# A change to a kernel

A Trainium2 kernel in Tile for eight cores. Each change is traced through the code before it is run; then its result is given, and at the end why.

## The inputs

From the reference program:

~~~python
kernel_name = 'mk_macaron_d2_jaxref_r4_cdb059'
~~~

The reference program's inputs, by name, type and shape, before any split over the cores:

~~~text
L0_attn_emb: bfloat16 [8, 512, 256]
L0_attn_W1: bfloat16 [256, 256]
L0_attn_W2: bfloat16 [256, 256]
L0_attn_W3: bfloat16 [256, 256]
L0_attn_Wo: bfloat16 [256, 256]
L0_ffn_gate_w: bfloat16 [2, 256]
L0_ffn_w1: bfloat16 [2, 256, 1024]
L0_ffn_b1: bfloat16 [2, 1024]
L0_ffn_w2: bfloat16 [2, 1024, 256]
L0_ffn_b2: bfloat16 [2, 256]
L0_ffn_sw1: bfloat16 [256, 1024]
L0_ffn_sb1: bfloat16 [1024]
L0_ffn_sw2: bfloat16 [1024, 256]
L0_ffn_sb2: bfloat16 [256]
L1_attn_Wq: bfloat16 [256, 1024]
L1_attn_Wk: bfloat16 [256, 256]
L1_attn_Wv: bfloat16 [256, 256]
L1_attn_Wo: bfloat16 [1024, 256]
L1_ffn_w_gate: bfloat16 [704, 256]
L1_ffn_w_up: bfloat16 [704, 256]
L1_ffn_w_down: bfloat16 [256, 704]
~~~

## The kernel

This version passes the check below.

~~~python
import math
import numpy as np
import ml_dtypes
import concourse.bass as bass
import concourse.tile as tile
from concourse import mybir
BF = mybir.dt.bfloat16
F32 = mybir.dt.float32
U16 = mybir.dt.uint16
U32 = mybir.dt.uint32
I32 = mybir.dt.int32
ALU = mybir.AluOpType
ACTF = mybir.ActivationFunctionType
AX = mybir.AxisListType
ALL = ("core_a", "core_b", "hbm")
def input_shard_spec():
    return {
        "L0_attn_emb": (ALL, None, None),
        "L1_ffn_w_down": (ALL, None),
    }
def _consts():
    ident = np.eye(128, dtype=np.float32)
    r0 = np.zeros((128, 128), np.float32)
    for i in range(0, 128, 2):
        r0[i + 1, i] = -1.0
        r0[i, i + 1] = 1.0
    r1 = np.zeros((128, 128), np.float32)
    for h in range(0, 128, 64):
        for i in range(32):
            r1[h + i + 32, h + i] = -1.0
            r1[h + i, h + i + 32] = 1.0
    mats = np.concatenate([ident, r0, r1], axis=1).astype(ml_dtypes.bfloat16)
    inv0 = (1.0 / 10000.0 ** (np.arange(0, 32, 2, dtype=np.float32) / np.float32(32))).astype(np.float32)
    t0 = (np.arange(64)[None, :] * 8 + np.arange(8)[:, None]).astype(np.float32)
    f0 = np.repeat(inv0, 2)[:, None, None] * t0[None]
    f0 = np.tile(f0.reshape(32, 512), (4, 1)).astype(np.float32)
    inv1 = (1.0 / 10000.0 ** (np.arange(0, 64, 2, dtype=np.float32) / np.float32(64))).astype(np.float32)
    f1 = np.concatenate([inv1, inv1])[:, None] * np.arange(512, dtype=np.float32)[None]
    f1 = np.tile(f1, (2, 1)).astype(np.float32)
    tabs = np.concatenate([np.cos(f0), np.sin(f0), np.cos(f1), np.sin(f1)], axis=1).astype(ml_dtypes.bfloat16)
    return mats, tabs
class K:
    pass
def kernel(tc: tile.TileContext, ins: dict, outs: list) -> None:
    nc = tc.nc
    from contextlib import ExitStack
    with ExitStack() as ctx:
        _build(ctx, tc, nc, ins, outs)
def _build(ctx, tc, nc, ins, outs):
    P = 128
    out = outs[0]
    cst = ctx.enter_context(tc.tile_pool(name="cst", bufs=1))
    wk = ctx.enter_context(tc.tile_pool(name="wk", bufs=2))
    sm = ctx.enter_context(tc.tile_pool(name="sm", bufs=4))
    ps = ctx.enter_context(tc.psum_pool(name="ps", bufs=1))
    phase = {"first": True}
    SLOTS = {
        "hp": (0, 1, 3),
        "ac": (3, 1, 1),
        "sb": (4, 1, 4),
        "hq": (0, 1, 3),
        "ad": (3, 1, 1),
        "se": (0, 2, 1),
        "st": (0, 2, 2),
        "fc": (0, 1, 2),
        "fd": (2, 1, 2),
        "sf": (0, 1, 2),
        "pr": (2, 1, 2),
        "acc": (4, 1, 2),
        "fa": (4, 1, 2),
        "fb": (6, 1, 2),
    }
    def bank(tag, shape=(512,), dtype=F32):
        b, _, n = SLOTS[tag]
        return ps.tile([P, *shape], dtype, name=tag, tag=tag, bufs=n, offset=b * 2048)
    def acc(tag="acc"):
        return bank("sb" if phase["first"] else tag)
    def trp(cols, tag="acc"):
        return bank("sb" if phase["first"] else tag, (cols * 2 // 2,), BF)
    mats_np, tabs_np = _consts()
    mats_d = nc.inline_tensor(mats_np, name="c_mats")
    tabs_d = nc.inline_tensor(tabs_np, name="c_tabs")
    pid = nc.sync.partition_id()
    blk = tc.block(schedule_with_timeline_sim=True)
    blk.__enter__()
    xb16 = cst.tile([P, 4, 256], BF, name="xb16")
    xv = ins["L0_attn_emb"][0, :, :].rearrange("(t p) e -> p t e", p=P)
    nc.sync.dma_start(xb16[:, 0:2, :], xv[:, 0:2, :])
    gw = cst.tile([P, 2, 256], BF, name="gw")
    nc.scalar.dma_start(gw[:], ins["L0_ffn_gate_w"][:, :].partition_broadcast(P))
    mats = cst.tile([P, 384], BF, name="mats")
    nc.scalar.dma_start(mats[:], mats_d[:, :])
    ident = mats[:, 0:128]
    nc.sync.dma_start(xb16[:, 2:4, :], xv[:, 2:4, :])
    bias_r = cst.tile([24, 128], BF, name="bias_r")
    nc.scalar.dma_start(bias_r[0:16, :], ins["L0_ffn_b1"][:, :].rearrange("e (j p) -> (e j) p", p=P))
    nc.scalar.dma_start(bias_r[16:24, :], ins["L0_ffn_sb1"][:].rearrange("(j p) -> j p", p=P))
    b2r = cst.tile([3, 256], BF, name="b2r")
    nc.scalar.dma_start(b2r[0:2, :], ins["L0_ffn_b2"][:, :])
    nc.scalar.dma_start(b2r[2:3, :], ins["L0_ffn_sb2"][:].rearrange("(o n) -> o n", o=1))
    w1 = []
    w2 = []
    for e in range(3):
        a = cst.tile([P, 2, 1024], BF, name=f"w1_{e}")
        b = cst.tile([P, 8, 256], BF, name=f"w2_{e}")
        src1 = ins["L0_ffn_sw1"][:, :] if e == 2 else ins["L0_ffn_w1"][e, :, :]
        src2 = ins["L0_ffn_sw2"][:, :] if e == 2 else ins["L0_ffn_w2"][e, :, :]
        w1.append((a, src1))
        w2.append((b, src2))
    for e in (2, 0, 1):
        nc.sync.dma_start(w1[e][0][:], w1[e][1].rearrange("(k p) n -> p k n", p=P))
        nc.sync.dma_start(w2[e][0][:], w2[e][1].rearrange("(j p) n -> p j n", p=P))
    w1 = [a for a, _ in w1]
    w2 = [a for a, _ in w2]
    gu_raw = cst.tile([88, 2, 256], BF, name="gu_raw")
    for i, nm in enumerate(("L1_ffn_w_gate", "L1_ffn_w_up")):
        v = ins[nm][:, :].rearrange("(b j) k -> j b k", j=16)
        for jj in range(2):
            nc.sync.dma_start(
                gu_raw[jj * 44 : (jj + 1) * 44, i, :], v[bass.ds(pid * 2 + jj, 1), :, :].rearrange("o b k -> (o b) k")
            )
    dn_raw = cst.tile([32, 704], BF, name="dn_raw")
    nc.sync.dma_start(dn_raw[:], ins["L1_ffn_w_down"][:, :])
    tabs = cst.tile([P, 4, 512], BF, name="tabs")
    nc.sync.dma_start(tabs[:], tabs_d[:, :].rearrange("p (a f) -> p a f", a=4))
    wa_raw = cst.tile([P, 4, 2, 256], BF, name="wa_raw", tag="every", bufs=2)
    for i, nm in enumerate(("L0_attn_W1", "L0_attn_W2", "L0_attn_W3", "L0_attn_Wo")):
        nc.sync.dma_start(wa_raw[:, i, :, :], ins[nm][:, :].rearrange("(m p) e -> p m e", p=P))
    wq_raw = cst.tile([P, 2, 1024], BF, name="wq_raw", tag="every", bufs=2)
    nc.sync.dma_start(wq_raw[:], ins["L1_attn_Wq"][:, :].rearrange("(k p) n -> p k n", p=P))
    wkv = cst.tile([P, 2, 2, 256], BF, name="wkv")
    nc.sync.dma_start(wkv[:, :, 0, :], ins["L1_attn_Wk"][:, :].rearrange("(k p) n -> p k n", p=P))
    nc.sync.dma_start(wkv[:, :, 1, :], ins["L1_attn_Wv"][:, :].rearrange("(k p) n -> p k n", p=P))
    wo1 = cst.tile([P, 8, 256], BF, name="wo1")
    nc.sync.dma_start(wo1[:], ins["L1_attn_Wo"][:, :].rearrange("(c p) n -> p c n", p=P))
    X = [cst.tile([P, 256], F32, name=f"X{t}") for t in range(4)]
    mhalf = cst.tile([P, 2], F32, name="mhalf")
    nc.gpsimd.memset(mhalf[:], -0.5)
    ones = cst.tile([P, 128], BF, name="ones")
    nc.vector.memset(ones[:], 1.0)
    gd = cst.tile([P, 256], F32, name="gd")
    nc.vector.tensor_sub(gd[:], gw[:, 1, :], gw[:, 0, :])
    bt = trp(32)
    nc.tensor.transpose(bt[:, 0:24], bias_r[:], ident[0:24, 0:24])
    bias = cst.tile([P, 24], F32, name="bias")
    nc.vector.tensor_copy(bias[:], bt[:, 0:24])
    wq = cst.tile([P, 2, 1024], BF, name="wq")
    wo_pm = cst.tile([P, 2, 256], BF, name="wo_pm")
    def ln_stats(src):
        st = sm.tile([P, 6], F32, name="st")
        nc.vector.bn_stats(st[:], src)
        mv = sm.tile([P, 2], F32, name="mv")
        nc.vector.bn_aggr(mv[:], st[:])
        ve = sm.tile([P, 1], F32, name="ve")
        nc.gpsimd.tensor_scalar(ve[:], mv[:, 1:2], 1e-5, None, ALU.add)
        rs = sm.tile([P, 1], F32, name="rs")
        nc.gpsimd.tensor_tensor(rs[:], ve[:], mhalf[:, 0:1], ALU.pow)
        return mv, rs
    def normed(src, dst, mv, rs, act=False):
        if act:
            nb = sm.tile([P, 1], F32, name="nb")
            nc.vector.scalar_tensor_tensor(nb[:], mv[:, 0:1], -1.0, rs[:], ALU.mult, ALU.mult)
            nc.scalar.activation(dst, src, ACTF.Identity, bias=nb[:], scale=rs[:])
            return
        nc.vector.tensor_scalar(dst, src, mv[:, 0:1], rs[:], ALU.subtract, ALU.mult)
    flip = [0]
    def evac(dst, src):
        flip[0] ^= 1
        if flip[0]:
            nc.vector.tensor_copy(dst, src)
        else:
            nc.scalar.copy(dst, src)
    den = cst.tile([P, 96], F32, name="den")
    flags = cst.tile([P, 8, 2], BF, name="flags")
    def guard_send():
        lo = sm.tile([P, 96], BF, name="lo", bufs=1)
        nc.gpsimd.tensor_scalar(lo[:], den[:], 1e-30, None, ALU.is_le)
        hi = sm.tile([P, 96], BF, name="hi", bufs=1)
        nc.gpsimd.tensor_scalar(hi[:], den[:], 1e30, None, ALU.is_lt)
        bad = sm.tile([P, 96], BF, name="bad", bufs=1)
        nc.gpsimd.tensor_tensor(bad[:], hi[:], lo[:], ALU.subtract)
        a = acc()
        nc.tensor.matmul(a[:, 0:96], lhsT=ones[:], rhs=bad[:], start=True, stop=True)
        low = sm.tile([P, 1], F32, name="low", bufs=1)
        nc.vector.tensor_reduce(low[:], a[:, 0:96], axis=AX.X, op=ALU.min)
        fl = sm.tile([P, 2], BF, name="fl", bufs=1)
        nc.vector.tensor_scalar(fl[:], low[:].to_broadcast([P, 2]), -1.0, 128.0, ALU.mult, ALU.add)
        with tc.collective(replica_groups=[list(range(8))], shared_outs=[flags[:]], sems=1) as cc:
            (recv,) = cc.sems
            inc = cc.remote_dma_broadcast_einops(flags[:], fl[:], remote_sem=recv, repeat="R p f -> S p R f")
            cc.wait_inc(recv, inc, acquire=[flags[:]])
    def guard_value():
        m = sm.tile([1, 1], I32, name="anybad", bufs=1)
        nc.vector.tensor_reduce(m[:], flags[0:1, :, :], axis=AX.XY, op=ALU.max)
        return nc.values_load(m[0:1, 0:1], min_val=0, max_val=128)
    def true_max_exp(dst, lhsT, rhs, scale):
        sp = acc("sb" if phase["first"] else "sf")
        w = 512 // len(rhs)
        for i, r in enumerate(rhs):
            nc.tensor.matmul(sp[:, w * i : w * i + w], lhsT=lhsT, rhs=r, start=True, stop=True)
        mx = sm.tile([P, 1], F32, name="mx")
        nc.vector.tensor_reduce(mx[:], sp[:], axis=AX.X, op=ALU.max)
        nm = sm.tile([P, 1], F32, name="nm")
        nc.vector.tensor_scalar(nm[:], mx[:], -scale, None, ALU.mult)
        e = wk.tile([P, 512], BF, name="esafe", tag="A")
        nc.scalar.activation(e[:], sp[:], ACTF.Exp, bias=nm[:], scale=scale)
        tp = trp(512)
        for kt in range(4):
            nc.tensor.transpose(tp[:, kt * 128 : (kt + 1) * 128], e[:, kt * 128 : (kt + 1) * 128], ident)
        nc.scalar.copy(dst, tp[:].rearrange("p (k q) -> p k q", k=4))
    def ffn0_prep(tiles, hold, first):
        nt = len(tiles)
        xTs = wk.tile([P, 2, nt * 128], BF, name=f"xTs{nt}")
        xTe = wk.tile([P, 2, 2, nt * 128], BF, name=f"xTe{nt}")
        hold.append((xTe, xTs))
        src = [xb16[:, t, :] if first else X[t][:] for t in tiles]
        lns = [ln_stats(s) for s in src]
        yield "D", 0.45 * nt, 1.1
        xns = []
        for q in range(nt):
            mv, rs = lns[q]
            xn = wk.tile([P, 3, 256], BF, name="xn3", bufs=3)
            normed(src[q], xn[:, 2, :], mv, rs)
            xns.append(xn)
            tp = trp(256, "hq")
            for k in range(2):
                nc.tensor.transpose(tp[:, k * 128 : (k + 1) * 128], xn[:, 2, k * 128 : (k + 1) * 128], ident)
            nc.scalar.copy(xTs[:, :, q * 128 : (q + 1) * 128], tp[:].rearrange("p (k t) -> p k t", k=2))
            yield "D", 0.35, 0.1
        for q in range(nt):
            mv, rs = lns[q]
            xn = xns[q]
            junk = wk.tile([P, 256], F32, name="junk", bufs=1)
            g = sm.tile([P, 1], F32, name="g")
            nc.vector.scalar_tensor_tensor(
                junk[:], src[q], mv[:, 0:1], gd[:], ALU.subtract, ALU.mult, accum_out=g[:]
            )
            m1 = sm.tile([P, 1], F32, name="m1")
            nc.vector.tensor_scalar(m1[:], g[:], 0.0, None, ALU.is_gt)
            nc.vector.tensor_scalar(xn[:, 1, :], xn[:, 2, :], m1[:], None, ALU.mult)
            nc.vector.tensor_sub(xn[:, 0, :], xn[:, 2, :], xn[:, 1, :])
            yield "D", 0.9, 0.2
            tp = trp(512, "hq")
            for e in range(2):
                for k in range(2):
                    nc.tensor.transpose(
                        tp[:, (e * 2 + k) * 128 : (e * 2 + k + 1) * 128], xn[:, e, k * 128 : (k + 1) * 128], ident
                    )
            nc.vector.tensor_copy(
                xTe[:, :, :, q * 128 : (q + 1) * 128], tp[:].rearrange("p (e k t) -> p e k t", e=2, k=2)
            )
            yield "D", 0.35, 0.1
    def ffn0_main(tiles, hold, first, dve):
        xTe, xTs = hold[0]
        nt = len(tiles)
        ac = bank("ac" if phase["first"] else "ad")
        nc.tensor.matmul(
            ac[:, 0 : nt * 256],
            lhsT=ones[0:3, :],
            rhs=b2r[:, :].unsqueeze(1).to_broadcast([3, nt, 256]),
            start=True,
            stop=False,
        )
        todo = []
        def second(item):
            n, e, j, hT = item
            for q in range(nt):
                nc.tensor.matmul(
                    ac[:, q * 256 : (q + 1) * 256],
                    lhsT=hT[:, q * 128 : (q + 1) * 128],
                    rhs=w2[e][:, j, :],
                    start=False,
                    stop=(n == 23 and q == nt - 1),
                )
        w = nt * 128
        for n in range(24):
            e, j = (2, 0, 1)[n // 8], n % 8
            hp = bank("hp" if phase["first"] else "hq")
            for k in range(2):
                nc.tensor.matmul(
                    hp[:, 0:w],
                    lhsT=w1[e][:, k, j * 128 : (j + 1) * 128],
                    rhs=xTs[:, k, :] if e == 2 else xTe[:, e, k, :],
                    start=(k == 0),
                    stop=(k == 1),
                )
            hT = wk.tile([P, w], BF, name=f"hT{nt}", bufs=6)
            bc = bias[:, e * 8 + j : e * 8 + j + 1]
            if n % dve != dve - 1:
                nc.scalar.activation(hT[:], hp[:, 0:w], ACTF.Relu, bias=bc)
            else:
                nc.vector.tensor_scalar(hT[:], hp[:, 0:w], bc, 0.0, ALU.add, ALU.max)
            todo.append((n, e, j, hT))
            if len(todo) > (3 if nt == 2 else 5):
                second(todo.pop(0))
            yield "P", 0.27 * nt, 0.0
        while todo:
            second(todo.pop(0))
        yield "P", 0.5, 0.4
        for q in range(nt):
            t = tiles[q]
            src = xb16[:, t, :] if first else X[t][:]
            nc.vector.scalar_tensor_tensor(X[t][:], ac[:, q * 256 : (q + 1) * 256], 0.5, src, ALU.mult, ALU.add)
        yield "D", 0.35 * nt, 0.15
    waT = cst.tile([P, 3, 2, 256], BF, name="waT")
    woT = cst.tile([P, 2, 256], BF, name="woT")
    def attn0_weights():
        for m in range(2):
            nc.gpsimd.tensor_copy(
                wo_pm[:, m, :].rearrange("p (q s) -> p q s", q=8),
                wa_raw[:, 3, m, :].rearrange("p (s q) -> p q s", q=8),
            )
        for k in range(2):
            for cp in range(2):
                nc.gpsimd.tensor_copy(
                    wq[:, k, cp * 512 : (cp + 1) * 512].rearrange("p (g e d) -> p g e d", g=4, e=2),
                    wq_raw[:, k, cp * 512 : (cp + 1) * 512].rearrange("p (e g d) -> p g e d", e=2, g=4),
                )
        for i in range(3):
            tp = trp(512, "acc")
            for m in range(2):
                for k in range(2):
                    nc.tensor.transpose(
                        tp[:, k * 256 + m * 128 : k * 256 + (m + 1) * 128],
                        wa_raw[:, i, m, k * 128 : (k + 1) * 128],
                        ident,
                    )
            evac(waT[:, i, :, :], tp[:].rearrange("p (k n) -> p k n", k=2))
            yield 2.0
        tp = trp(512, "acc")
        for m in range(2):
            for kc in range(2):
                nc.tensor.transpose(
                    tp[:, kc * 256 + m * 128 : kc * 256 + (m + 1) * 128],
                    wo_pm[:, m, kc * 128 : (kc + 1) * 128],
                    ident,
                )
        evac(woT[:], tp[:].rearrange("p (k n) -> p k n", k=2))
        yield 0.5
    o0 = cst.tile([P, 4, 256], BF, name="o0")
    def attn0(t, safe=False):
        xT = wk.tile([P, 2, 128], BF, name="xTa")
        mv, rs = ln_stats(X[t][:])
        yield "D", 0.45, 1.1
        xn = wk.tile([P, 256], BF, name="xn1")
        normed(X[t][:], xn[:], mv, rs)
        tp = trp(256)
        for k in range(2):
            nc.tensor.transpose(tp[:, k * 128 : (k + 1) * 128], xn[:, k * 128 : (k + 1) * 128], ident)
        nc.vector.tensor_copy(xT[:], tp[:].rearrange("p (k t) -> p k t", k=2))
        yield "D", 0.6, 0.6
        qk = acc()
        for pb in range(8):
            for k in range(2):
                for w in range(2):
                    for g in range(2):
                        r = 32 * (2 * w + g)
                        nc.tensor.matmul(
                            qk[r : r + 32, pb * 64 : (pb + 1) * 64],
                            lhsT=waT[:, w, k, pb * 32 : (pb + 1) * 32],
                            rhs=xT[:, k, g * 64 : (g + 1) * 64],
                            start=(k == 0),
                            stop=(k == 1),
                            tile_position=(0, r),
                        )
        qkb = wk.tile([P, 512], BF, name="qkb", tag="qkb", bufs=2)
        nc.scalar.copy(qkb[:], qk[:])
        A = wk.tile([P, 512], BF, name="A0", tag="A")
        B = wk.tile([P, 512], BF, name="B0", tag="B")
        nc.vector.tensor_mul(A[:], qkb[:], tabs[:, 0, :])
        nc.vector.tensor_mul(B[:], qkb[:], tabs[:, 1, :])
        yield "P", 0.9, 0.6
        yield "D", 0.7, 0.2
        vp = acc()
        for g in range(2):
            for o in range(2):
                for k in range(2):
                    nc.tensor.matmul(
                        vp[64 * o : 64 * o + 64, g * 128 : (g + 1) * 128],
                        lhsT=xT[:, k, g * 64 : (g + 1) * 64],
                        rhs=waT[:, 2, k, :].rearrange("p (kt o d) -> p o kt d", o=2, d=32)[:, o, :, :],
                        start=(k == 0),
                        stop=(k == 1),
                    )
        v0 = wk.tile([P, 2, 4, 33], BF, name="v0")
        nc.gpsimd.memset(v0[:], 1.0)
        nc.vector.tensor_copy(v0[:, :, :, 0:32], vp[:, 0:256].rearrange("p (g kt d) -> p g kt d", g=2, kt=4))
        yield "P", 0.3, 0.0
        rp = [acc("sb"), acc("sb")]
        for w in range(2):
            m = slice(64 * w, 64 * w + 64)
            nc.tensor.matmul(rp[w][0:64, :], lhsT=ident[:, m], rhs=A[:], start=True, stop=False)
            nc.tensor.matmul(
                rp[w][0:64, :], lhsT=mats[:, 128 + 64 * w : 192 + 64 * w], rhs=B[:], start=False, stop=True
            )
        qkT = wk.tile([64, 2, 512], BF, name="qkT0", bufs=2)
        nc.scalar.copy(
            qkT[:, 0, :].rearrange("p (u b s) -> p b u s", u=2, b=8),
            rp[0][0:64, :].rearrange("p (b u s) -> p b u s", b=8, u=2),
        )
        nc.vector.tensor_copy(qkT[:, 1, :], rp[1][0:64, :])
        yield "P", 1.3, 0.2
        yield "D", 0.9, 0.1
        ex = wk.tile([P, 4, 2, 512], BF, name="ex", tag="ex", bufs=3)
        for g in range(2 if safe else 0):
            for c in range(4):
                true_max_exp(
                    ex[:, :, g, c * 128 : (c + 1) * 128],
                    qkT[32 * g : 32 * g + 32, 0, c * 128 : (c + 1) * 128],
                    [qkT[32 * g : 32 * g + 32, 1, 256 * i : 256 * i + 256] for i in range(2)],
                    1.0 / math.sqrt(8.0),
                )
        for kt in range(0 if safe else 4):
            for g in range(2):
                sp = acc("sb")
                nc.tensor.matmul(
                    sp[:],
                    lhsT=qkT[32 * g : 32 * g + 32, 1, kt * 128 : (kt + 1) * 128],
                    rhs=qkT[32 * g : 32 * g + 32, 0, :],
                    start=True,
                    stop=True,
                )
                nc.scalar.activation(ex[:, kt, g, :], sp[:], ACTF.Exp, scale=1.0 / math.sqrt(8.0))
                yield "A", 0.5, 0.0
        yield 0.3
        ac = acc()
        for g in range(2):
            for c in range(4):
                for kt in range(4):
                    nc.tensor.matmul(
                        ac[:, (c * 2 + g) * 33 : (c * 2 + g + 1) * 33],
                        lhsT=ex[:, kt, g, c * 128 : (c + 1) * 128],
                        rhs=v0[:, g, kt, :],
                        start=(kt == 0),
                        stop=(kt == 3),
                    )
        a = ac[:, 0:264].rearrange("p (c g d) -> p c g d", c=4, g=2)
        rd = den[:, t * 8 : t * 8 + 8].rearrange("p (c g d) -> p c g d", c=4, d=1)
        nc.vector.reciprocal(rd, a[:, :, :, 32:33])
        nc.vector.tensor_mul(
            o0[:, :, t * 64 : t * 64 + 64].rearrange("p c (g d) -> p c g d", g=2),
            a[:, :, :, 0:32],
            rd.to_broadcast([P, 4, 2, 32]),
        )
        yield "P", 0.9, 0.2
        yield "D", 0.5, 0.2
    def attn0_out(u):
        for st in range(2):
            t = u * 2 + st
            f = acc()
            for kc in range(2):
                nc.tensor.matmul(
                    f[:, 0:256],
                    lhsT=woT[:, kc, st * 128 : (st + 1) * 128],
                    rhs=o0[:, u * 2 + kc, :],
                    start=(kc == 0),
                    stop=(kc == 1),
                )
            nc.vector.tensor_add(X[t][:], X[t][:], f[:, 0:256])
        yield 1.0
    def quant_w(dst, src, rows, nb):
        n = nb * 16
        am = sm.tile([P, 44], F32, name="am_w", bufs=2)
        nc.vector.tensor_reduce(am[0:rows, 0:nb], src, axis=AX.X, op=ALU.max, apply_absolute_value=True)
        sc = sm.tile([P, 44], F32, name="sc_w", bufs=2)
        nc.vector.tensor_scalar(sc[0:rows, 0:nb], am[0:rows, 0:nb], 1.0 / 6.0, 1e-12, ALU.mult, ALU.max)
        iv = sm.tile([P, 44], F32, name="iv_w", bufs=2)
        nc.vector.reciprocal(iv[0:rows, 0:nb], sc[0:rows, 0:nb])
        nc.vector.tensor_scalar(iv[0:rows, 0:nb], iv[0:rows, 0:nb], 1.0 - 2.0**-22, None, ALU.mult)
        v = wk.tile([P, 704], F32, name="v_w", bufs=1)
        C = wk.tile([P, 704], F32, name="C_w", bufs=1)
        vv = v[0:rows, 0:n].rearrange("p (b j) -> p b j", j=16)
        cv = C[0:rows, 0:n].rearrange("p (b j) -> p b j", j=16)
        nc.vector.tensor_mul(vv, src, iv[0:rows, 0:nb].unsqueeze(2).to_broadcast([rows, nb, 16]))
        nc.vector.tensor_scalar(
            C[0:rows, 0:n].bitcast(U32), v[0:rows, 0:n].bitcast(U32), 0x7F800000, 0x00400000, ALU.bitwise_and, ALU.bitwise_or
        )
        nc.vector.tensor_scalar(C[0:rows, 0:n], C[0:rows, 0:n], 2.0**22, 1.5 * 2.0**22, ALU.mult, ALU.max)
        nc.vector.tensor_add(v[0:rows, 0:n], v[0:rows, 0:n], C[0:rows, 0:n])
        nc.vector.tensor_sub(v[0:rows, 0:n], v[0:rows, 0:n], C[0:rows, 0:n])
        nc.vector.tensor_mul(dst, vv, sc[0:rows, 0:nb].unsqueeze(2).to_broadcast([rows, nb, 16]))
        yield 3.0
    def quant_a(dst, src, nb, floor=1e-12):
        n = nb * 16
        am = sm.tile([P, 44], F32, name="am")
        nc.vector.tensor_reduce(
            am[:, 0:nb], src.rearrange("p j b -> p b j"), axis=AX.X, op=ALU.max, apply_absolute_value=True
        )
        w = n / 1600
        yield "D", 0.06 + 1.7 * w, 0.13
        sc = sm.tile([P, 44], F32, name="sc")
        nc.vector.tensor_scalar(sc[:, 0:nb], am[:, 0:nb], 1.0 / 6.0, floor, ALU.mult, ALU.max)
        i16 = sm.tile([P, 44], BF, name="i16")
        with nc.allow_low_precision("bf16 reciprocal of the block scale"):
            nc.vector.reciprocal(i16[:, 0:nb], sc[:, 0:nb])
        s16 = sm.tile([P, 44], BF, name="s16")
        nc.gpsimd.tensor_copy(s16[:, 0:nb], sc[:, 0:nb])
        yield "D", 0.2 + 0.5 * w, 0.1
        v = wk.tile([P, 704], BF, name="v_a")
        C = wk.tile([P, 704], BF, name="C_a")
        r = wk.tile([P, 704], BF, name="r_a")
        def jb(x):
            return x[:, 0:n].rearrange("p (j b) -> p j b", j=16)
        def bc(x):
            return x[:, 0:nb].unsqueeze(1).to_broadcast([P, 16, nb])
        nc.vector.tensor_mul(jb(v), src, bc(i16))
        yield "D", 0.06 + 0.86 * w, 0.12
        nc.vector.tensor_scalar(C[:, 0:n].bitcast(U16), v[:, 0:n].bitcast(U16), 0x7F80, 0x0040, ALU.bitwise_and, ALU.bitwise_or)
        yield "D", 0.06 + 0.44 * w, 0.12
        nc.vector.tensor_scalar(C[:, 0:n], C[:, 0:n], 64.0, 96.0, ALU.mult, ALU.max)
        yield "D", 0.06 + 0.44 * w, 0.12
        nc.vector.tensor_add(r[:, 0:n], v[:, 0:n], C[:, 0:n])
        yield "D", 0.06 + 0.86 * w, 0.12
        nc.vector.tensor_sub(r[:, 0:n], r[:, 0:n], C[:, 0:n])
        yield "D", 0.06 + 0.86 * w, 0.12
        nc.vector.tensor_mul(dst, jb(r), bc(s16))
        yield "D", 0.06 + 0.86 * w, 0.2
    NG = 544
    mine = cst.tile([P, NG], BF, name="mine")
    G = cst.tile([P, 8, NG], BF, name="G")
    def fp4_weights():
        nc.gpsimd.memset(mine[:], 0.0)
        guq = cst.tile([88, 2, 256], BF, name="guq")
        for i in range(2):
            yield from quant_w(
                guq[:, i, :].rearrange("p (j b) -> p b j", j=16),
                gu_raw[:, i, :].rearrange("p (b j) -> p b j", j=16),
                88,
                16,
            )
        dnq = cst.tile([32, 704], BF, name="dnq")
        yield from quant_w(
            dnq[:, :].rearrange("p (j b) -> p b j", j=16),
            dn_raw[:, :].rearrange("p (b j) -> p b j", j=16),
            32,
            44,
        )
        tp = trp(544, "acc")
        for i in range(2):
            for k in range(2):
                o = i * 176 + k * 88
                nc.tensor.transpose(tp[:, o : o + 88], guq[:, i, k * 128 : (k + 1) * 128], ident[0:88, 0:88])
        for c in range(6):
            o = 352 + c * 32
            f = min(c * 128, 576)
            nc.tensor.transpose(tp[:, o : o + 32], dnq[:, f : f + 128], ident[0:32, 0:32])
        nc.vector.tensor_copy(mine[:, 0:512], tp[:, 0:512])
        nc.vector.tensor_copy(mine[64:128, 512:544], tp[64:128, 512:544])
        with tc.collective(replica_groups=[list(range(8))], shared_outs=[G[:]], sems=1) as cc:
            (recv,) = cc.sems
            inc = cc.remote_dma_broadcast_einops(G[:], mine[:], remote_sem=recv, repeat="R p f -> S p R f")
            cc.wait_inc(recv, inc, acquire=[G[:]])
        yield 1.0
    def ffn1(t, dst, fa, act=True, gate=None, silu=False):
        mv, rs = ln_stats(X[t][:])
        yield "D", 0.45, 1.1
        xn = wk.tile([P, 256], BF, name="xn4", tag="xn1")
        normed(
            X[t][:].rearrange("p (b j) -> p b j", j=16), xn[:].rearrange("p (j b) -> p b j", j=16), mv, rs, act
        )
        yield "A" if act else "D", 0.45, 0.2
        xq = wk.tile([P, 256], BF, name="xq")
        yield from quant_a(xq[:].rearrange("p (j b) -> p j b", j=16), xn[:].rearrange("p (j b) -> p j b", j=16), 16)
        while gate is not None and gate not in done:
            yield 0.2
        tp = trp(256, fa)
        for k in range(2):
            nc.tensor.transpose(tp[:, k * 128 : (k + 1) * 128], xq[:, k * 128 : (k + 1) * 128], ident)
        xqT = wk.tile([P, 2, 128], BF, name="xqT")
        nc.scalar.copy(xqT[:], tp[:].rearrange("p (k t) -> p k t", k=2))
        yield "P", 0.2, 0.2
        yield "A", 0.3, 0.1
        h = wk.tile([P, 2, 352], BF, name="h1")
        def gate_up(hv, i):
            a = acc(fa)
            for k in range(2):
                nc.tensor.matmul(
                    a[:, 0:352],
                    lhsT=xqT[:, k, :],
                    rhs=G[:, hv * 4 : hv * 4 + 4, i * 176 + k * 88 : i * 176 + (k + 1) * 88],
                    start=(k == 0),
                    stop=(k == 1),
                )
            return a
        for hv in range(2):
            ga = gate_up(hv, 0)
            ua = gate_up(hv, 1)
            yield "P", 1.0, 0.1
            th = wk.tile([P, 352], BF, name="th")
            if silu:
                nc.scalar.activation(th[:], ga[:, 0:352], ACTF.Silu)
            else:
                nc.scalar.activation(th[:], ga[:, 0:352], ACTF.Tanh, scale=0.5)
            if act:
                ub = wk.tile([P, 352], BF, name="ub")
                nc.scalar.copy(ub[:], ua[:, 0:352])
            yield "A", 0.7 if act else 0.35, 0.2
            s = th
            if not silu:
                s = wk.tile([P, 352], BF, name="sg")
                nc.vector.scalar_tensor_tensor(s[:], th[:], 1.0, ga[:, 0:352], ALU.add, ALU.mult)
                yield "D", 0.43, 0.1
            nc.vector.tensor_mul(h[:, hv, :], s[:], ub[:] if act else ua[:, 0:352])
            yield "D", 0.25 if act else 0.43, 0.1
        yield 0.05
        hq = wk.tile([P, 704], BF, name="hq")
        yield from quant_a(hq[:].rearrange("p (j b) -> p j b", j=16), h[:].rearrange("p a (j b) -> p (a j) b", j=8), 44, 1e-12 if silu else 2e-12)
        tp = trp(768, fa)
        for c in range(6):
            f = min(c * 128, 576)
            nc.tensor.transpose(tp[:, c * 128 : (c + 1) * 128], hq[:, f : f + 128], ident)
        hT = wk.tile([P, 6, 128], BF, name="hqT")
        nc.scalar.copy(hT[:], tp[:].rearrange("p (c t) -> p c t", c=6))
        yield "P", 0.6, 0.2
        yield "A", 0.7, 0.2
        a = acc(fa)
        for c in range(6):
            nc.tensor.matmul(
                a[:, 0:256],
                lhsT=hT[:, c, :],
                rhs=G[:, :, 352 + c * 32 : 352 + (c + 1) * 32],
                start=(c == 0),
                stop=(c == 5),
            )
        yield "P", 1.0, 0.2
        nc.vector.scalar_tensor_tensor(dst, a[:, 0:256], 0.5 if silu else 0.25, X[t][:], ALU.mult, ALU.add)
        yield "D", 0.35, 0.15
    qTt = [cst.tile([P, 8, 128], BF, name=f"qT{t}") for t in range(4)]
    kTt = [cst.tile([P, 2, 128], BF, name=f"kT{t}") for t in range(4)]
    v1t = [cst.tile([P, 4, 65], BF, name=f"v1_{t}") for t in range(4)]
    xT1t = [None] * 4
    PRE = ("pr", "pr", "fa", "fb")
    def rotate1(t, dst, A, B, n, copy):
        rp = acc(PRE[t])
        nc.tensor.matmul(rp[:, 0 : n * 128], lhsT=ident, rhs=A, start=True, stop=False)
        nc.tensor.matmul(rp[:, 0 : n * 128], lhsT=mats[:, 256:384], rhs=B, start=False, stop=True)
        copy(dst, rp[:, 0 : n * 128].rearrange("p (m t) -> p m t", m=n))
    def attn1_keys(t):
        copy = nc.scalar.copy if t < 2 else nc.vector.tensor_copy
        eng = "A" if t < 2 else "D"
        nc.gpsimd.memset(v1t[t][:], 1.0)
        xT1 = xT1t[t] = wk.tile([P, 2, 128], BF, name="xT1", bufs=4)
        ts = slice(t * 128, t * 128 + 128)
        mv, rs = ln_stats(X[t][:])
        yield "D", 0.45, 1.2
        xn = wk.tile([P, 256], BF, name="xn1")
        normed(X[t][:], xn[:], mv, rs, t < 2)
        tp = trp(256, PRE[t])
        for k in range(2):
            nc.tensor.transpose(tp[:, k * 128 : (k + 1) * 128], xn[:, k * 128 : (k + 1) * 128], ident)
        copy(xT1[:], tp[:].rearrange("p (k t) -> p k t", k=2))
        yield eng, 0.5, 0.4
        yield eng, 0.3, 0.2
        kp = acc(PRE[t])
        for m in range(2):
            for k in range(2):
                nc.tensor.matmul(
                    kp[:, m * 128 : (m + 1) * 128],
                    lhsT=wkv[:, k, 0, m * 128 : (m + 1) * 128],
                    rhs=xT1[:, k, :],
                    start=(k == 0),
                    stop=(k == 1),
                )
        kb = wk.tile([P, 2, 128], BF, name="kb")
        copy(kb[:], kp[:, 0:256].rearrange("p (m t) -> p m t", m=2))
        kA = wk.tile([P, 2, 128], BF, name="kA")
        kB = wk.tile([P, 2, 128], BF, name="kB")
        nc.vector.tensor_mul(kA[:], kb[:], tabs[:, 2, ts].unsqueeze(1).to_broadcast([P, 2, 128]))
        nc.vector.tensor_mul(kB[:], kb[:], tabs[:, 3, ts].unsqueeze(1).to_broadcast([P, 2, 128]))
        yield "P", 0.5, 0.1
        yield eng, 0.3, 0.1
        yield "D", 0.4, 0.1
        rotate1(t, kTt[t][:], kA[:], kB[:], 2, copy)
        yield "P", 0.3, 0.1
        vp = acc(PRE[t])
        for k in range(2):
            nc.tensor.matmul(vp[:, 0:256], lhsT=xT1[:, k, :], rhs=wkv[:, k, 1, :], start=(k == 0), stop=(k == 1))
        copy(v1t[t][:, :, 0:64], vp[:, 0:256].rearrange("p (c d) -> p c d", c=4))
        yield eng, 0.6, 0.1
    def attn1_queries(t):
        copy = nc.scalar.copy if t < 2 else nc.vector.tensor_copy
        xT1 = xT1t[t]
        ts = slice(t * 128, t * 128 + 128)
        qb = wk.tile([P, 8, 128], BF, name="qb", tag="qb", bufs=1)
        for h in range(0, 8, 4):
            qp = acc(PRE[t])
            qv = qp[:].rearrange("p (m t) -> p m t", m=4)
            for m in range(4):
                for k in range(2):
                    nc.tensor.matmul(
                        qv[:, m, :],
                        lhsT=wq[:, k, (h + m) * 128 : (h + m + 1) * 128],
                        rhs=xT1[:, k, :],
                        start=(k == 0),
                        stop=(k == 1),
                    )
            nc.scalar.copy(qb[:, h : h + 4, :], qv)
            yield "P", 1.0, 0.0
        A = wk.tile([P, 8, 128], BF, name="A1", tag="A")
        B = wk.tile([P, 8, 128], BF, name="B1", tag="B")
        yield "A", 1.0, 0.2
        for h in range(0, 8, 4):
            nc.vector.tensor_mul(
                A[:, h : h + 4, :], qb[:, h : h + 4, :], tabs[:, 2, ts].unsqueeze(1).to_broadcast([P, 4, 128])
            )
            nc.vector.tensor_mul(
                B[:, h : h + 4, :], qb[:, h : h + 4, :], tabs[:, 3, ts].unsqueeze(1).to_broadcast([P, 4, 128])
            )
        yield "D", 1.35, 0.1
        for h in range(0, 8, 4):
            rotate1(t, qTt[t][:, h : h + 4, :], A[:, h : h + 4, :], B[:, h : h + 4, :], 4, copy)
        yield "P", 1.0, 0.1
        yield "A" if t < 2 else "D", 1.0, 0.1
    def attn1(qts, ready, safe=False):
        o = {}
        def av(unit, e):
            qt, cp, ex = unit
            if cp == 0 and e == 0:
                o[qt] = wk.tile([P, 1024], BF, name="o1")
            c = 2 * cp + e
            ac = acc()
            for g in range(4):
                for kt in range(4):
                    nc.tensor.matmul(
                        ac[:, g * 65 : (g + 1) * 65],
                        lhsT=ex[:, kt, e, g * 128 : (g + 1) * 128],
                        rhs=v1t[kt][:, c, :],
                        start=(kt == 0),
                        stop=(kt == 3),
                    )
            a = ac[:, 0:260].rearrange("p (g d) -> p g d", g=4)
            s0 = 32 + qt * 16 + c * 4
            rd = den[:, s0 : s0 + 4].unsqueeze(2)
            nc.vector.reciprocal(rd, a[:, :, 64:65])
            nc.vector.tensor_mul(
                o[qt][:, c * 256 : (c + 1) * 256].rearrange("p (g d) -> p g d", g=4),
                a[:, :, 0:64],
                rd.to_broadcast([P, 4, 64]),
            )
        def finish(qt):
            tp = trp(1024)
            for c in range(8):
                nc.tensor.transpose(tp[:, c * 128 : (c + 1) * 128], o[qt][:, c * 128 : (c + 1) * 128], ident)
            oT = wk.tile([P, 8, 128], BF, name="oT", bufs=1)
            (nc.vector.tensor_copy if qt < 2 else nc.scalar.copy)(oT[:], tp[:].rearrange("p (c t) -> p c t", c=8))
            yield "P", 0.5, 0.1
            yield "D", 0.6, 0.1
            f = acc()
            for c in range(8):
                nc.tensor.matmul(f[:, 0:256], lhsT=oT[:, c, :], rhs=wo1[:, c, :], start=(c == 0), stop=(c == 7))
            nc.vector.tensor_add(X[qt][:], X[qt][:], f[:, 0:256])
            ready.add(("attn1", qt))
        def score(unit, kt, st="st"):
            qt, cp, ex = unit
            sp = bank(st, (2, 512))
            for e in range(2):
                nc.tensor.matmul(
                    sp[:, e, :],
                    lhsT=kTt[kt][64 * e : 64 * e + 64, cp, :],
                    rhs=qTt[qt][64 * e : 64 * e + 64, cp * 4 : cp * 4 + 4, :],
                    start=True,
                    stop=True,
                )
            nc.scalar.activation(ex[:, kt, :, :], sp[:], ACTF.Exp, scale=0.125)
        def new(qt, cp):
            return (qt, cp, wk.tile([P, 4, 2, 512], BF, name="ex1", tag="ex", bufs=3))
        early = {}
        if not safe:
            for qt, cp, need in ((0, 0, "k0"), (0, 1, "k0"), (1, 0, "k1")):
                early[qt, cp] = None
            for upto in range(3):
                while f"k{upto}" not in ready or (upto < 2 and f"r{upto}" not in ready):
                    yield 0.2
                for u in early:
                    if u[0] > upto:
                        continue
                    if early[u] is None:
                        early[u] = new(*u)
                        kts = range(upto + 1)
                    else:
                        kts = [upto]
                    for kt in kts:
                        score(early[u], kt, "st" if "r1" in ready else "se")
                        yield "A", 0.9, 0.0
            while "k3" not in ready:
                yield 0.2
        yield "ahead", 4.0
        prev = None
        for qt in qts:
            for cp in range(2):
                while not safe and f"r{qt}" not in ready:
                    yield 0.2
                unit = early.get((qt, cp)) or new(qt, cp)
                if safe:
                    for e in range(2):
                        for g in range(4):
                            true_max_exp(
                                unit[2][:, :, e, g * 128 : (g + 1) * 128],
                                qTt[qt][64 * e : 64 * e + 64, cp * 4 + g, :],
                                [kTt[i][64 * e : 64 * e + 64, cp, :] for i in range(4)],
                                0.125,
                            )
                for kt in range(4):
                    if not safe and not ((qt, cp) in early and kt < 3):
                        score(unit, kt)
                        yield "A", 0.9, 0.0
                if prev is not None:
                    for e in range(2):
                        av(prev, e)
                        yield "P", 0.8, 0.0
                if prev is not None and prev[1] == 1:
                    yield from finish(prev[0])
                prev = unit
        ready.add("scores")
        av(prev, 0)
        av(prev, 1)
        yield "P", 1.6, 0.3
        yield from finish(prev[0])
        yield "P", 1.0, 0.1
        yield "D", 0.4, 0.1
    done = set()
    def run(*gens):
        live = [[0.0, i, g[1] if isinstance(g, tuple) else g] for i, g in enumerate(gens)]
        ahead = [g[0] if isinstance(g, tuple) else 0.0 for g in gens]
        free = {}
        while live:
            it = min(live, key=lambda x: (x[0] - ahead[x[1]], x[1]))
            try:
                step = next(it[2])
            except StopIteration:
                live.remove(it)
                continue
            if isinstance(step, tuple) and step[0] == "ahead":
                ahead[it[1]] = step[1]
                continue
            if isinstance(step, tuple):
                it[0] = free[step[0]] = max(it[0], free.get(step[0], 0.0)) + step[1]
                step = step[2]
            it[0] += step
    def chain(*gens):
        for g in gens:
            yield from g
    def task(name, gen, *after):
        while not all(a in done for a in after):
            yield 0.2
        yield from gen
        done.add(name)
    def send(t):
        every = cst.tile([P, 8, 256], BF, name="every", tag="every", bufs=2)
        with tc.collective(replica_groups=[list(range(8))], shared_outs=[every[:]], sems=1) as cc:
            (recv,) = cc.sems
            inc = cc.remote_dma_broadcast_einops(every[:], Y[t][:], remote_sem=recv, repeat="R p f -> S p R f")
            cc.wait_inc(recv, inc, acquire=[every[:]])
        nc.sync.dma_start(out[:, t * 128 : (t + 1) * 128, :].rearrange("r p f -> p r f"), every[:])
        yield 0.5
    Y = [cst.tile([P, 256], BF, name=f"Y{t}") for t in range(4)]
    def lazy(f, *a):
        yield from f(*a)
    def once(f):
        f()
        yield 0.5
    def network():
        ca = [[0, 1], [2, 3]]
        cb = [[0], [1], [2], [3]]
        ha = [[] for _ in ca]
        hb = [[] for _ in cb]
        tasks = []
        for i, c in enumerate(ca):
            tasks.append(task(f"p{i}", ffn0_prep(c, ha[i], True), *([f"p{i - 1}"] if i else [])))
        for i, c in enumerate(ca):
            tasks.append(
                task(f"f{i}", lazy(ffn0_main, c, ha[i], True, 2 if i else 4), f"p{i}", *([f"f{i - 1}"] if i else []))
            )
        tasks.append(task("wa", attn0_weights(), "p1"))
        tasks.append(task("wf", fp4_weights(), "f1"))
        for t in range(4):
            tasks.append(task(f"a{t}", attn0(t), f"f{t // 2}", "wa"))
        tasks.append(task("u0", attn0_out(0), "a0", "a1", "a2", "a3"))
        tasks.append(task("u1", attn0_out(1), "u0"))
        run(*tasks)
        tasks = []
        phase["first"] = False
        for i, c in enumerate(cb):
            after = ["u0" if c[0] < 2 else "u1"] + ([f"g{i - 2}"] if i > 1 else [])
            tasks.append((1.0, task(f"q{i}", ffn0_prep(c, hb[i], False), *after)))
        for i, c in enumerate(cb):
            after = [f"q{i}"] + ([f"g{i - 1}"] if i else [])
            tasks.append((1.0, task(f"g{i}", lazy(ffn0_main, c, hb[i], False, 4), *after)))
        for t in range(4):
            tasks.append(((0.4, 0.3, 0.8, 1.2)[t], task(f"h{t}", ffn1(t, X[t][:], ("fa", "fb")[t % 2], silu=False), f"g{[0,1,2,3][t]}")))
        for t in range(4):
            tasks.append(((-0.2, -0.2, 0.2, 1.2)[t], task(f"k{t}", attn1_keys(t), f"h{t}")))
        for t in range(4):
            tasks.append((-0.5 if t < 2 else -1.2, task(f"r{t}", lazy(attn1_queries, t), f"k{t}")))
        tasks.append((-1.0, task("at", attn1(range(4), done), "k0")))
        for t in range(4):
            tasks.append(task(f"y{t}", ffn1(t, Y[t][:], ("fb", "fb", "fc", "fd")[t], t > 0, "scores" if t > 0 else None, t > 0), ("attn1", t)))
            if t == 3:
                tasks.append(task("gs", once(guard_send), "s2"))
            tasks.append(task(f"s{t}", send(t), f"y{t}", *(["gs"] if t == 3 else [])))
        run(*tasks)
    network()
    blk.__exit__(None, None, None)
    anybad = guard_value()
    with tc.If(anybad != 0):
        hold = [[], [], [], []]
        halves = ([0, 1], [2, 3])
        phase["first"] = True
        for i, c in enumerate(halves):
            run(chain(ffn0_prep(c, hold[i], True), lazy(ffn0_main, c, hold[i], True, 2)))
        run(chain(*[attn0(t, True) for t in range(4)], attn0_out(0), attn0_out(1)))
        phase["first"] = False
        for i, c in enumerate(halves):
            run(chain(ffn0_prep(c, hold[2 + i], False), lazy(ffn0_main, c, hold[2 + i], False, 2)))
        run(chain(*[ffn1(t, X[t][:], "fa") for t in range(4)], *[lazy(f, t) for t in range(4) for f in (attn1_keys, attn1_queries)]))
        for t in range(4):
            run(chain(attn1([t], set(), True), ffn1(t, Y[t][:], "fb"), send(t)))
~~~

## The check

Each version is built for the chip and then run in the instruction-level simulator with its race detector on. The run must end, and the outputs must be finite and agree with the reference within bounds. A version can fail by a data race, a semaphore race, a deadlock, NaN or inf, wrong values, a read of memory that it has not written, or a refusal by the build. The simulator fills memory that was never written with NaN and refuses most reads of bytes that still belong to an earlier tile. Tile gives a tile its slot at its first write; tiles of one tag take their slots in the order in which the code first writes them, while other ready work may be reordered; a deadlock over slots is found when the kernel is built.

## Change 1, to the kernel above

~~~diff
--- before.py
+++ after.py
@@ -382,7 +382,7 @@
                         start=(k == 0),
                         stop=(k == 1),
                     )
-        v0 = wk.tile([P, 2, 4, 33], BF, name="v0")
+        v0 = wk.tile([P, 2, 4, 33], BF, name="v0", bufs=4)
         nc.gpsimd.memset(v0[:], 1.0)
         nc.vector.tensor_copy(v0[:, :, :, 0:32], vp[:, 0:256].rearrange("p (g kt d) -> p g kt d", g=2, kt=4))
         yield "P", 0.3, 0.0
@@ -393,7 +393,7 @@
             nc.tensor.matmul(
                 rp[w][0:64, :], lhsT=mats[:, 128 + 64 * w : 192 + 64 * w], rhs=B[:], start=False, stop=True
             )
-        qkT = wk.tile([64, 2, 512], BF, name="qkT0", bufs=2)
+        qkT = wk.tile([64, 2, 512], BF, name="qkT0", bufs=4)
         nc.scalar.copy(
             qkT[:, 0, :].rearrange("p (u b s) -> p b u s", u=2, b=8),
             rp[0][0:64, :].rearrange("p (b u s) -> p b u s", b=8, u=2),
@@ -868,9 +868,8 @@
         for i, c in enumerate(ca):
             tasks.append(task(f"p{i}", ffn0_prep(c, ha[i], True), *([f"p{i - 1}"] if i else [])))
         for i, c in enumerate(ca):
-            tasks.append(
-                task(f"f{i}", lazy(ffn0_main, c, ha[i], True, 2 if i else 4), f"p{i}", *([f"f{i - 1}"] if i else []))
-            )
+            f = task(f"f{i}", lazy(ffn0_main, c, ha[i], True, 2 if i else 4), f"p{i}", *([f"f{i - 1}"] if i else []))
+            tasks.append((6.0, f))
         tasks.append(task("wa", attn0_weights(), "p1"))
         tasks.append(task("wf", fp4_weights(), "f1"))
         for t in range(4):
~~~

### Trace

1. The diff, hunk by hunk.
 - `v0`: tag in `wk` goes from the default 2 slots to 4.
 - `qkT0`: 2 slots to 4.
 - `f0`, `f1`: appended as `(6.0, f)`, so `run` sets `ahead` to 6.0. This alters only the order in which the generators emit code, hence the slot order of PSUM tag `sb` and of SBUF tags.

2. Space. The growth is 2×544 + 2×2048 = 5184 bytes per partition, so the total is needed, with rows padded to 32 bytes.
 - `cst`: inputs and small constants `xb16` to `b2r` 4608; `w1`, `w2` 24576; `gu_raw`, `dn_raw`, `tabs` 6528; `every` 8192; `wkv`, `wo1` 6144; `X` 4096; `mhalf`, `ones`, `gd`, `bias` 1408; `wq`, `wo_pm` 5120; `den`, `flags` 416; `waT`, `woT`, `o0` 6144; `mine`, `G` 9792; `guq`, `dnq` 2432; `qT`, `kT`, `v1`, `Y` 8192+2048+2176+2048. Sum 93920.
 - `wk`: A, B 8192; xTs/xTe 9216; xn3 4608; junk 1024; hT 4608; xTa, xn1, qkb 4096; v0 2176; qkT0 8192; ex 24576; v_w, C_w 5632; v_a, C_a, r_a 8448; xq, xqT 2048; h1 2816; th, ub, sg 4224; hq, hqT 5888; xT1 2048; kb, kA, kB 3072; qb, o1, oT 8192. Sum 109056.
 - `sm`: about 5280.
 - Total 208256. The Trainium skill's SBUF page gives 224 − 16 = about 208 KiB, or 212992. About 4.7 KB remains, so it fits.

3. Can the spin loops of `f0`, `f1` hang `run`? Each wait yields 0.2, so the key rises and others get picked. `f0` waits for `p0`, and `ffn0_main` reads `hold[0]` only after that, through `lazy`. `f` is a plain value passed at once, so no late binding arises. This closes.

4. Run the scheduler by hand. `p0` ends at 6.0; `f0` has spun to time 12.0 (key 6.0). Its 24 steps of 0.54 take it to about 24.96, and it ends near 27.2 (key 21.2), leaving D free at 27.06. `p1` ends at 12.0 and `wa` at 18.5. So `a0`, `a1` start at 21.2, and `f1` starts at time 27.2. `f1` competes for P with both `qk` steps and ends at key about 38.35, with D free at 44.2. Then `a2`, `a3`, `wf` start.

5. `ac` has one buffer and `f1` needs `f0` in `done`, so its two tiles in this `run` are sequential. `hp` tiles are consumed in the emitting step. `hT2` holds at most four live tiles of six slots. No slot is held across the new order.

6. Are all four `attn0` open together, and which tiles cross their yields?
 - `xTa` (2 slots): `a0` emits its `vp`, the last read, near 45.1; `a2` writes its own near 46.45. `a1` emits `vp` near 46.7; `a3` writes near 46.9. Each third use follows the last read of the tile it replaces, narrowly.
 - tags A, B (2 slots): `a0` and `a1` read theirs in `rp` near 45.4 and 47.0; `a2` writes at 47.7 and `a3` at 49.2. Closed.
 - `v0`, `qkT0`: `a2` writes them near 50.7 to 51 and `a3` near 52, while `a0` does not read `v0` in its last matmul until 54.4. Two slots would be exceeded here; four tiles into `bufs=4` need no release. Closed.

7. `ex` stays at `bufs=3`. Does `a3` write its `ex` before `a0` emits its last reads? `a0` begins exps at 48.1; sharing A with `a1` from 49.6, its eighth ends at 54.1 and its `ac` matmuls are emitted at 54.4. `a3` reaches its first exp near 55.1. The fourth `ex` thus comes after the release in code order.

8. `sb` has four banks. Could a tile be kept over a yield and block another task? `tp`, `qk`, `vp`, both `rp`, `sp` and the attention `ac` are each evacuated in the step that writes them, before its yield. Their consumers' slots were shown in steps 6 and 7 to be released by earlier code or, for `v0` and `qkT0`, to need no release; `qkb` is last read in the step that writes it. No cycle.

9. `mv`, `rs` (4 slots): at most two per prep and two attention pairs are open, so the count holds. `wf` starts after `f1` and uses its bufs=1 `v_w`, `C_w` within a step; its collective is still emitted in the first `run`, before `G` is read in the second. Arithmetic is unchanged, and Tile draws dependencies from the accesses, so moved emission keeps X updates ordered: `attn0` still requires its `f`.

10. Forecast: no fault was found. The riskiest access is the fourth `ex` (with `a3`'s `xTa` close behind), closed by `a0`'s `lhsT=ex[:, kt, g, ...]` matmuls being emitted first. Remaining doubt is over hand-rounded times and the few spare kilobytes. The version should pass.

Verdict before the run: it passes the check (chance of passing: 80 in 100).

### Result

The version passed the check.

## Why change 1 passed

A near version deadlocked:

~~~text
concourse.bass_interp.DeadlockException: Deadlock detected!
Tile v0_1164 (needed by I-1165, InstMemset from kernel.py::386) is waiting for a slot of tag 'v0' (without tag= or offset=, a tile's tag is its name) of pool 'wk' (bufs=2); all of that tag's slots are held by v0_927, v0_954.
Tile ad_1645 (needed by I-1646, InstMatmult from kernel.py::257) is waiting for a slot of tag 'ad' (without tag= or offset=, a tile's tag is its name) of pool 'ps' (bufs=1); all of that tag's slots are held by ad_1482.
[cut]
~~~

From that version to this one:

~~~diff
--- before.py
+++ after.py
@@ -383,5 +383,5 @@
                         stop=(k == 1),
                     )
-        v0 = wk.tile([P, 2, 4, 33], BF, name="v0")
+        v0 = wk.tile([P, 2, 4, 33], BF, name="v0", bufs=4)
         nc.gpsimd.memset(v0[:], 1.0)
         nc.vector.tensor_copy(v0[:, :, :, 0:32], vp[:, 0:256].rearrange("p (g kt d) -> p g kt d", g=2, kt=4))
@@ -394,5 +394,5 @@
                 rp[w][0:64, :], lhsT=mats[:, 128 + 64 * w : 192 + 64 * w], rhs=B[:], start=False, stop=True
             )
-        qkT = wk.tile([64, 2, 512], BF, name="qkT0", bufs=2)
+        qkT = wk.tile([64, 2, 512], BF, name="qkT0", bufs=4)
         nc.scalar.copy(
             qkT[:, 0, :].rearrange("p (u b s) -> p b u s", u=2, b=8),
~~~

With `tasks.append((6.0, f))`, which stands in both versions, `f1` finishes early in emission order. `a2` and `a3` therefore start while `a0` and `a1` still have their last reads of `v0` and `qkT` to come. The rule, stated with the check, is that a tile takes its slot at its first write and tiles of one tag do so in code order.

The near run shows the break. `v0_1164`, needed by the `nc.gpsimd.memset(v0[:], 1.0)`, finds both slots held by `v0_927` and `v0_954`, likely those of `a0` and `a1`.

The message is cut, so the rest of the cycle is likely this. An unevacuated `vp` keeps an `sb` bank, and `rp` does too while a third `qkT0` waits. `sb` has four banks, and `a0` needs later ones for its scores and `ac` before its `v0` can be released. The `ad_1645` wait is likely downstream.

`bufs=4` on `v0` and on `qkT0` gives each of the four `attn0` calls in the main block its own slot, so neither copy waits for an earlier call. Raising only one of the two was not run. The growth fits: 5184 bytes, to a total of about 208256 of about 212,800.

On a chip. No chip run of this version is shown, and a pass in the simulator leaves that open.

The trace in hindsight. The forecast was right. Step 6 decided it: "Two slots would be exceeded here", which the near run confirms.

Step 4 is false in "ends near 27.2": 24.96 + 0.5 + 0.4 + 0.7 + 0.15 gives about 26.7, with D free at about 26.56. Its "key about 38.35" for `f1` recounts to about 37.3 with the 0.2 polls counted, or 37.5 if their rounding delays `f0` by one poll, so later times shift too. Redone, `a0` and `a1` still emit `vp` before `a2` and `a3` write `xTa`, so that conclusion stands.

The byte sums in step 2 recount exactly. The pass settles step 10's doubts about space and about the slots of `ex` and `xTa`.

To carry over. When a change lets more generators be open at once, count for each pool tag how many tiles are written before the code emits the last read of the oldest. Then check which shared PSUM banks a blocked evacuation would hold.
